# A change to a kernel

A Trainium2 kernel in Tile for eight cores. Each change is traced through the code before it is run; then its result is given, and at the end why.

## The inputs

From the reference program:

~~~python
kernel_name = 'mk_prb_d2_jaxref_r8_9c1601'
~~~

The reference program's inputs, by name, type and shape, before any split over the cores:

~~~text
L0_attn_hidden_states: bfloat16 [2, 1024, 256]
L0_attn_q_w: bfloat16 [256, 256]
L0_attn_q_b: bfloat16 [256]
L0_attn_k_w: bfloat16 [256, 256]
L0_attn_k_b: bfloat16 [256]
L0_attn_v_w: bfloat16 [256, 256]
L0_attn_v_b: bfloat16 [256]
L0_attn_o_w: bfloat16 [256, 256]
L0_attn_o_b: bfloat16 [256]
L0_ffn_W_up: bfloat16 [1024, 256]
L0_ffn_W_gate: bfloat16 [1024, 256]
L0_ffn_W_down: bfloat16 [256, 1024]
L1_attn_q_w: bfloat16 [256, 256]
L1_attn_k_w: bfloat16 [256, 256]
L1_attn_v_w: bfloat16 [256, 256]
L1_attn_q_b: bfloat16 [256]
L1_attn_k_b: bfloat16 [256]
L1_attn_v_b: bfloat16 [256]
L1_attn_out_w: bfloat16 [256, 256]
L1_attn_out_b: bfloat16 [256]
L1_ffn_SU_ug: bfloat16 [256]
L1_ffn_SU_dp: bfloat16 [1024]
L1_ffn_Wscale_ug: bfloat16 [2048]
L1_ffn_Wscale_dp: bfloat16 [256]
L1_ffn_W_up: bfloat16 [1024, 256]
L1_ffn_W_gate: bfloat16 [1024, 256]
L1_ffn_W_down: bfloat16 [256, 1024]
~~~

## The kernel

This version passes the check below. Parts that the changes do not touch are left out, as marked.

~~~python
import ml_dtypes
import numpy as np
from concourse import mybir
import concourse.bass as bass
AF = mybir.ActivationFunctionType
OP = mybir.AluOpType
AX = mybir.AxisListType
BF = mybir.dt.bfloat16
F32 = mybir.dt.float32
ALL = ("core_a", "core_b", "hbm")
GROUPS = [list(range(8))]
def input_shard_spec():
# ... lines 13 to 21 left out
def _hadamard(n):
    h = np.ones((1, 1), np.float32)
    while h.shape[0] < n:
        h = np.block([[h, h], [h, -h]])
    return h.astype(np.float32)
def kernel(tc, ins, outs):
    nc = tc.nc
    V, S, G, PE, SP = nc.vector, nc.scalar, nc.gpsimd, nc.tensor, nc.sync
# ... lines 30 to 39 left out
            for d in range(16):
                sel[16 * (4 * jp + c) + d, jp, 32 * c + d] = 1.0
    cst_b = nc.inline_tensor(np.concatenate([blk, h128, -h128, sel.reshape(128, 256)], 1).astype(ml_dtypes.bfloat16), name="cst_b")
    inv = 1.0 / 10000.0 ** (np.arange(0, 16, 2, dtype=np.float32) / 16)
    ang = np.arange(1024, dtype=np.float32)[None, :] * inv[p % 8][:, None].astype(np.float32)
    sgn = np.where(p % 16 < 8, -1.0, 1.0)[:, None]
    rope = np.zeros((128, 4, 2, 256), np.float32)
    rope[:, :, 0, :] = np.cos(ang).reshape(128, 4, 256)
    rope[:, :, 1, :] = (np.sin(ang) * sgn).reshape(128, 4, 256)
    rope_d = nc.inline_tensor(rope.transpose(1, 0, 2, 3).copy(), name="rope_tab")
    ET = mybir.EngineType
    with tc.sbuf_pool(name="sb", bufs=1) as sb, \
            tc.manual_schedule(engines={ET.PE, ET.Activation, ET.DVE, ET.Pool, ET.SP}):
        def T(shape, dt, name):
            return sb.tile(shape, dt, name=name)
        def mm(o, l, r, first, last=False):
            PE.matmul(o, lhsT=l, rhs=r, start=first, stop=last, skip_group_check=True)
        def fl(ap):
            return ap.rearrange("p a b -> p (a b)")
        gshape = {"easum": [128, 8, 3], "e0": [128, 8, 8, 32], "e2u": [128, 8, 256], "e2g": [128, 8, 256],
                  "ekv": [128, 8, 34], "e2b": [128, 8, 256], "e1": [128, 12, 8, 32], "e3a": [128, 8, 512], "ek0": [128, 8, 256],
                  "ev": [128, 8, 512], "ek1": [128, 8, 256], "e3b": [128, 8, 256], "fin0": [128, 8, 256],
                  "fin1": [128, 8, 256], "fin2": [128, 8, 256]}
        gat = {n: T(sh, F32 if n in ("easum", "ekv") else BF, n) for n, sh in gshape.items()}
        cctx = tc.collective(replica_groups=GROUPS, shared_outs=[t[:] for t in gat.values()], sems=len(gat))
        cc = cctx.__enter__()
        gsem = dict(zip(gat, cc.sems))
        def bcast(n, src, pat="R p f -> S p R f", dst=None):
            dst = gat[n][:] if dst is None else dst
            cc.remote_dma_broadcast_einops(dst, src, remote_sem=gsem[n], repeat=pat)
            cc.wait_inc(gsem[n], 16, acquire=[dst])
        u0 = T([128, 3, 256], BF, "u0")
        SP.dma_start(out=u0[:, 0, :], in_=ins["L0_ffn_W_up"][:, :])
        SP.dma_start(out=u0[:, 1, :], in_=ins["L0_ffn_W_gate"][:, :])
        SP.dma_start(out=u0[:, 2, :].rearrange("p (t e) -> p t e", t=2),
                     in_=ins["L0_ffn_W_down"][:, :].rearrange("(t p) e -> p t e", p=128))
        ca = T([128, 256], BF, "ca")
        SP.dma_start(out=ca[:], in_=cst_a[:, :])
        wn0 = T([128, 256], BF, "wn0")
        x = T([128, 2, 256], BF, "x")
        SP.dma_start(out=x[:], in_=ins["L0_attn_hidden_states"][0, :, :].rearrange("(t p) d -> p t d", p=128))
        for i, n in enumerate(("q", "k", "v", "o")):
            (SP, SP, G, G)[i].dma_start(out=wn0[32 * i:32 * i + 32, :], in_=ins[f"L0_attn_{n}_w"][:, :])
        cbm = T([128, 640], BF, "cbm")
        ident, nident = ca[:, 0:128], ca[:, 128:256]
        mask, had, nhad = cbm[:, 0:128], cbm[:, 128:256], cbm[:, 256:384]
        rowb = T([128, 8, 256], BF, "rowb")
        V.memset(rowb[:], 0.0)
        rows = {}
        for i, n in enumerate(("L0_attn_k_b", "L0_attn_v_b", "L0_attn_q_b", "L0_attn_o_b", "L1_attn_k_b",
                               "L1_attn_v_b", "L1_attn_q_b", "L1_attn_out_b")):
            rows[n] = rowb[:, i, :]
        def row_dma(n):
            SP.dma_start(out=rows[n][0:1, :], in_=ins[n][:].unsqueeze(0))
        wn1 = T([128, 256], BF, "wn1")
        for i, n in enumerate(("q", "k", "v", "out")):
            SP.dma_start(out=wn1[32 * i:32 * i + 32, :], in_=ins[f"L1_attn_{n}_w"][:, :])
        for n in ("L0_attn_k_b", "L0_attn_v_b", "L0_attn_q_b"):
            row_dma(n)
        u1 = T([128, 2, 256], BF, "u1")
        brA = T([12, 128], BF, "brA")
        SP.dma_start(out=cbm[:], in_=cst_b[:, :])
        SP.dma_start(out=brA[2:4, :], in_=ins["L1_ffn_SU_ug"][:].rearrange("(t p) -> t p", t=2))
        SP.dma_start(out=brA[4:12, :], in_=ins["L1_ffn_SU_dp"][:].rearrange("(t p) -> t p", t=8))
        SP.dma_start(out=u1[:, 0, :], in_=ins["L1_ffn_W_up"][:, :])
        SP.dma_start(out=u1[:, 1, :], in_=ins["L1_ffn_W_gate"][:, :])
        for n in ("L0_attn_o_b", "L1_attn_k_b", "L1_attn_q_b", "L1_attn_v_b"):
            row_dma(n)
        pid_sp = SP.partition_id()
        cs = T([128, 2, 256], F32, "cs")
        pos = SP.snap(pid_sp % 4)
        SP.dma_start(out=cs[:].unsqueeze(0).rearrange("a p b c -> p a b c"),
                     in_=rope_d[bass.ds(pos, 1), :, :, :].rearrange("a p b c -> p a b c"))
        d1 = T([32, 1024], BF, "d1")
        SP.dma_start(out=d1[:], in_=ins["L1_ffn_W_down"][:, :])
        dsc = T([32, 1], BF, "dsc")
        SP.dma_start(out=dsc[:], in_=ins["L1_ffn_Wscale_dp"][:].unsqueeze(1))
        row_dma("L1_attn_out_b")
        wrm = T([128, 512], BF, "wrm")
        V.memset(wrm[:], 0.0)
# ... lines 120 to 125 stand in the diff
        V.memset(onesf[:], 1.0)
        pwr = T([128, 2], F32, "pwr")
        V.memset(pwr[:], -0.5)
        epsc = T([128, 1], F32, "epsc")
        V.memset(epsc[:], 1e-6)
        va = T([128, 2, 2, 130], BF, "va")
        V.memset(va[:, :, :, 128:130], 1.0)
        pid_v = V.partition_id()
        b4 = V.snap((pid_v // 4) * 4)
        dum = T([128, 1], F32, "dum")
        S.activation(dum[:], epsc[:], AF.Exp)
        psa = tc.psum_pool(name="psa", bufs=1)
        pa = psa.__enter__()
        nps = [0]
        def PS(bank, shape, dt, name):
            nps[0] += 1
            return pa.tile(shape, dt, name=name, tag=f"p{nps[0]}", bufs=1, offset=2048 * bank)
        def warm(n, cols=512, bank=7):
            w = PS(bank, [128, 512], F32, "w")
            for _ in range(n):
                mm(w[:, 0:cols], wrm[:, 0:128], wrm[:, 0:cols], True, True)
        asum = T([128, 3], F32, "asum")
        ajunk = T([128, 3, 256], BF, "ajunk")
        for i in range(3):
            S.activation(ajunk[:, i, :], u0[:, i, :], AF.Abs, accum_out=asum[:, i:i + 1])
        easum = gat["easum"]
        bcast("easum", asum[:])
        ln = {}
        def ln_stat(src, tag, t):
            if t == 0:
# ... lines 156 to 162 stand in the diff
        def ln_apply(src, tag):
            mv, _, rs = ln[tag]
            xn = T([128, 2, 256], BF, f"xn{tag}")
# ... lines 166 to 178 stand in the diff
            PE.transpose(pw0[:, kt, :], wn0[:, 128 * kt:128 * kt + 128], ident)
        wt0 = T([128, 256], BF, "wt0")
        S.copy(wt0[:], fl(pw0[:]))
# ... lines 182 to 188 stand in the diff
        tsum = T([128, 3], F32, "tsum")
        V.tensor_reduce(tsum[:], pas[:].rearrange("p (r c) -> p c r", c=3), AX.X, OP.add)
        scl = T([128, 3], F32, "scl")
        V.tensor_scalar(scl[:], tsum[:], 1.0 / 262144.0, 1e-8, OP.mult, OP.add)
        thr = T([128, 2, 3], F32, "thr")
        V.tensor_scalar(thr[:, 0, :], scl[:], 0.5, None, OP.mult)
        V.tensor_scalar(thr[:, 1, :], scl[:], -0.5, None, OP.mult)
        hs0 = thr[:, 0, 0:1]
        tq = T([128, 3, 2, 256], BF, "tq")
        wt2 = T([128, 3, 256], BF, "wt2")
        qps = {}
        def quant_a(i, bank):
            V.tensor_scalar(tq[:, i, 0, :], u0[:, i, :], thr[:, 0, i:i + 1], None, OP.is_gt)
            V.tensor_scalar(tq[:, i, 1, :], u0[:, i, :], thr[:, 1, i:i + 1], None, OP.is_lt)
            pw2 = qps[i] = PS(bank, [128, 2, 128], F32, "pw2")
            for h in range(2):
                mm(pw2[:, h, :], tq[:, i, 0, 128 * h:128 * h + 128], ident, h == 0)
                mm(pw2[:, h, :], tq[:, i, 1, 128 * h:128 * h + 128], nident, False, True)
        def quant_b(i):
            S.copy(wt2[:, i, :], fl(qps[i][:]))
# ... lines 209 to 218 stand in the diff
        e2 = [gat["e2u"][:].rearrange("p r (k c) -> p r k c", k=2), gat["e2g"][:].rearrange("p r (k c) -> p r k c", k=2)]
        e2b = gat["e2b"]
        pid_g = G.partition_id()
        wsc = ins["L1_ffn_Wscale_ug"][:].rearrange("(a r p) -> a r p", a=2, r=8)
        G.dma_start(out=brA[0:2, :].unsqueeze(1), in_=wsc[:, bass.ds(pid_g, 1), :])
        warm(2)
        h0 = T([128, 8, 256], BF, "h0")
        th = T([128, 4, 512], BF, "th")
        ta = T([128, 4, 512], BF, "ta")
        gg = T([128, 4, 512], BF, "gg")
        def ffn0_mm(i, fp, bank):
            pf = PS(bank, [128, 2, 256], F32, "pf")
            for f in range(2):
# ... lines 232 to 245 stand in the diff
        kp = T([128, 2, 256], BF, "kp")
        for t in range(2):
            mm(pk[t][:], ones[:, 0:128], rows["L0_attn_k_b"], True)
            for kt in range(2):
                mm(pk[t][:], xt0[:, kt, 128 * t:128 * t + 128], e0v[:, kt, 1, :], False, kt == 1)
            S.activation(mk[:, t, :], pk[t][:], AF.Relu, scale=-1.0)
            S.activation(mk[:, t, :], mk[:, t, :], AF.Exp, scale=-1.0)
            V.scalar_tensor_tensor(kp[:, t, :], pk[t][:], 0.0, mk[:, t, :], OP.max, OP.add)
        for t in range(2):
            mm(pv0[:, t, :], ones[:, 0:128], rows["L0_attn_v_b"], t == 0)
            for kt in range(2):
                mm(pv0[:, t, :], xt0[:, kt, 128 * t:128 * t + 128], e0v[:, kt, 2, :], False, kt == 1)
# ... lines 258 to 264 stand in the diff
        for t in range(2):
            for m in range(2):
                mm(pc[:, m, :], kp[:, t, 128 * m:128 * m + 128], va[:, t, m, :], m == 0 and t == 0, t == 1)
        kvm = T([128, 2, 128], F32, "kvm")
        V.tensor_tensor(kvm[:], pc[:, :, 0:128], mask.unsqueeze(1).to_broadcast([128, 2, 128]), OP.mult)
        kvs = T([128, 2, 17], F32, "kvs")
        V.tensor_copy(kvs[:, :, 16:17], pc[:, :, 128:129])
# ... lines 272 to 300 stand in the diff
        pcb = PS(7, [128, 12], BF, "pcb")
        PE.transpose(pcb[:], brA[:], ident[0:12, 0:12])
        cb = T([128, 12], F32, "cb")
        S.copy(cb[:], pcb[:])
        su_ug, su_dp = cb[:, 2:4], cb[:, 4:12]
        du = T([128, 2, 128], BF, "du")
        for i in range(2):
# ... lines 308 to 322 stand in the diff
        for t in range(2):
# ... lines 324 to 367 stand in the diff
                mm(pu1[:, 2 * i + kt, :], u1[:, i, 128 * kt:128 * kt + 128], du[:, i, :], i == 0 and kt == 0, True)
# ... lines 369 to 379 stand in the diff
                mm(ph1[:, :, k2, :], nhad if (k2 == 1 and kt == 1) else had, utv[:, :, kt, :], k2 == 0 and kt == 0, kt == 1)
        wt3 = T([128, 2, 2, 128], BF, "wt3")
        for k2 in range(2):
            S.activation(wt3[:, :, k2, :], ph1[:, :, k2, :], AF.Copy, scale=su_ug[:, k2:k2 + 1])
# ... lines 384 to 408 stand in the diff
            ra = sb.tile([128, 2, 256], F32, name="ra", tag="ra", bufs=2)
            V.tensor_tensor(ra[:], pp[:], cs[:], OP.mult)
            V.tensor_tensor(dst[:, m, :], ra[:, 0, :], ra[:, 1, :], OP.add)
        qm = T([128, 2, 2, 2, 128], BF, "qm")
# ... lines 413 to 447 stand in the diff
        def kcopy(m):
            V.tensor_copy(kb[m][:].rearrange("p r t c -> p r (t c)"), ek[m][:, bass.ds(b4, 4), :])
        def vcopy():
# ... lines 451 to 467 stand in the diff
            h = f // 2
            if f % 2 == 0:
                pus[h] = PS(7, [128, 2, 256], F32, "pu")
            for kt in range(2):
                mm(pus[h][:, f % 2, :], e3av[:, f, 0, kt, :], xt1[:, kt, :], kt == 0 and f % 2 == 0, kt == 1)
            if f % 2 == 1:
                V.tensor_tensor(h1[:, 2 * h:2 * h + 2, :], gt1[:, 2 * h:2 * h + 2, :], pus[h][:], OP.mult)
        def down_hadamard():
            wb = T([128, 256], F32, "wb")
            src, dst = wa, wb
            for g in (1, 2, 4):
                sv = src[:].rearrange("p (a b c) -> p a b c", b=2, c=32 * g)
                dv = dst[:].rearrange("p (a b c) -> p a b c", b=2, c=32 * g)
                V.tensor_tensor(dv[:, :, 0, :], sv[:, :, 0, :], sv[:, :, 1, :], OP.add)
                V.tensor_tensor(dv[:, :, 1, :], sv[:, :, 0, :], sv[:, :, 1, :], OP.subtract)
                src, dst = dst, src
            wt4 = T([128, 8, 32], BF, "wt4")
            V.tensor_tensor(wt4[:], src[:].rearrange("p (t c) -> p t c", t=8),
                            su_dp.unsqueeze(2).to_broadcast([128, 8, 32]), OP.mult)
            bcast("e3b", fl(wt4[:]))
        e3b = gat["e3b"]
        e3bv = e3b[:].rearrange("p r (t c) -> p r t c", t=8)
        def ffn1_down(i):
            nonlocal y1
            if i == 0:
                y1 = PS(6, [128, 2, 256], F32, "y1")
                for t in range(2):
                    mm(y1[:, t, :], ones[:, 0:128], rows["L1_attn_out_b"], t == 0)
                return
            f = i - 1
            for t in range(2):
                mm(y1[:, t, :], h1[:, f, 128 * t:128 * t + 128], e3bv[:, :, f, :], False)
# ... lines 500 to 506 stand in the diff
                mm(pq1[0][:, j, :], e1v[:, kt, 4 * j, 128:256], xt1[:, kt, :], False, kt == 1)
            if j == 1:
                ropes(qT, pq1[0], 1)
                qmask(1)
                kcopy(1)
        tiles = ((0, 128), (128, 64), (192, 64))
        chunks = [(ti, m, jp, kc) for ti in range(3) for m in range(2) for jp in range(2) for kc in range((4, 2, 2)[ti])]
        prs = [None] * 32
        po, ost = {}, {}
        onek = T([128, 32], BF, "onek")
        G.memset(onek[:], 1.0)
        wop = T([128, 4, 256], BF, "wop")
        selv = cbm[:, 384:640].rearrange("p (j c) -> p j c", j=2)
        def scores(ci):
            ti, m, jp, kc = chunks[ci]
            q0, qw = tiles[ti]
            nk = 256 // qw
            s = PS(2 * (ci % 2), [128, 2, nk, 2 * qw], F32, "s")
            for kk in range(nk):
                b = kc * nk + kk
                for j in range(2):
                    r0 = 32 * (2 * jp + j)
                    mm(s[:, j, kk, :], kb[m][r0:r0 + 32, b // 2, b % 2, :],
                       qm[r0:r0 + 32, m, q0 // 128, :, q0 % 128:q0 % 128 + qw], kk == 0, True)
            prs[ci] = sb.tile([128, 2, nk, 2, qw], BF, name="pr", tag="pr", bufs=7)
            S.activation(prs[ci][:].rearrange("p a b c d -> p (a b c d)"),
                         s[:].rearrange("p a b c -> p (a b c)"), AF.Exp, scale=0.25)
        def values(ci):
            ti, m, jp, kc = chunks[ci]
            qw = tiles[ti][1]
            nk = 256 // qw
            if ti < 2:
                if jp == 0 and kc == 0:
                    po[ti, m] = PS(4 + m, [128, 2, qw], F32, "po")
                o, z = po[ti, m][:, jp, :], None
            else:
                if kc == 0 and (m == 1 or jp == 0):
                    po[ti, m, jp] = PS((4, 4, 5, 7)[2 * m + jp], [128, 2, 2 - m, qw], F32, "po2")
                t = po[ti, m, 0 if m == 0 else jp]
                o, z = t[:, 0, jp * (1 - m), :], t[:, 1, jp * (1 - m), :]
            fresh = kc == 0 and (jp == 0 or (ti == 2 and m == 1))
            for kk in range(nk):
                b = kc * nk + kk
                last = b == 7
                for j in range(2):
                    for e in range(2):
                        c = 2 * j + e
                        mm(o[32 * c:32 * c + 32, :], vb[:, b, 8 * m + 4 * jp + c, :], prs[ci][:, j, kk, e, :],
                           fresh and kk == 0, last)
                if z is not None:
                    for j in range(2):
                        for e in range(2):
                            c = 2 * j + e
                            mm(z[32 * c:32 * c + 32, :], onek[:], prs[ci][:, j, kk, e, :], False, last)
        def norm_a(ti, m):
            o = T([128, 2, tiles[ti][1]], BF, f"oT{ti}{m}")
            V.tensor_copy(o[:], po[ti, m][:])
            ost[ti, m] = o
        def norm_b(ti, m):
            qw = tiles[ti][1]
            pt = PS(4 + m, [qw, 2, 4, 32], BF, "pto")
            for g in range(2):
                PE.transpose(pt[:, g, :, :].rearrange("p a b -> p (a b)"), ost[ti, m][:, g, :], ident)
            rz = T([qw, 2, 4], F32, f"rz{ti}{m}")
            V.reciprocal(rz[:], pt[:, :, :, 16])
            on = T([qw, 2, 4, 16], BF, f"on{ti}{m}")
            V.tensor_tensor(on[:], pt[:, :, :, 0:16], rz[:].unsqueeze(3).to_broadcast([qw, 2, 4, 16]), OP.mult)
            ost[ti, m] = on
        def norm_c(ti, m):
            qw = tiles[ti][1]
            pt = PS(4 + m, [128, qw], BF, "ptc")
            PE.transpose(pt[:], ost[ti, m][:].rearrange("p a b c -> p (a b c)"), ident[0:qw, 0:qw])
            ot = T([128, qw], BF, f"ot{ti}{m}")
            V.tensor_copy(ot[:], pt[:])
            ost[ti, m] = ot
        def yrows(ti):
            q0, qw = tiles[ti]
            return slice(q0 % 128, q0 % 128 + qw), q0 // 128
        def norm_d(ti, m):
            r, t = yrows(ti)
            mm(y1[r, t, :], ost[ti, m][:], e1v[:, m, 3, :], False, m == 1)
        def norm_z(m, jps):
            t = po[2, m, 0 if m == 0 else jps[0]]
            n = len(jps)
            rz = T([128, n, 64], F32, f"rzz{m}{jps[0]}")
            V.reciprocal(rz[:], t[:, 1, :, :])
            at = T([128, n, 64], BF, f"at{m}{jps[0]}")
            V.tensor_tensor(at[:], t[:, 0, :, :], rz[:], OP.mult)
            ost[2, m, jps[0]] = at
        def norm_y(m, jps):
            r, t = yrows(2)
            for i, jp in enumerate(jps):
                mm(y1[r, t, :], ost[2, m, jps[0]][:, i, :], wop[:, 2 * m + jp, :], False, m == 1 and jp == 1)
        def out_weights(m):
            pw = PS(7, [128, 2, 256], F32, "pwo")
            for jp in range(2):
                mm(pw[:, jp, :], selv[:, jp, :], e1v[:, m, 3, :], jp == 0, True)
            V.tensor_copy(wop[:, 2 * m:2 * m + 2, :], pw[:])
        def store(ti):
            r, t = yrows(ti)
            qw = tiles[ti][1]
            res = T([128, 256], BF, f"res{ti}")
            V.tensor_tensor(res[r, :], y1[r, t, :], x1[r, t, :], OP.add)
            f = gat[f"fin{ti}"]
# ... lines 611 to 652 stand in the diff
        norm_y(1, (1,))
        store(2)
        psa.__exit__(None, None, None)
        cctx.__exit__(None, None, None)
~~~

## The check

Each version is built for the chip and then run in the instruction-level simulator with its race detector on. The run must end, and the outputs must be finite and agree with the reference within bounds. A version can fail by a data race, a semaphore race, a deadlock, NaN or inf, wrong values, a read of memory that it has not written, or a refusal by the build. The simulator fills memory that was never written with NaN and refuses most reads of bytes that still belong to an earlier tile. Tile gives a tile its slot at its first write; tiles of one tag take their slots in the order in which the code first writes them, while other ready work may be reordered; a deadlock over slots is found when the kernel is built. The race detector takes semaphore waits and drains, with what follows from them, as order. Queue order serves between TensorE's matmuls and transposes, except in the row-tile case below; on another engine it does not order a compute instruction's write after an earlier compute instruction's read, whatever the distance. It also counts as data races, when nothing orders them, two engines on one PSUM bank and 32-partition quadrant, reads included; two matmuls from different row tiles of one tiling mode into one bank and quadrant; and two Pool instructions in which different Q7 cores both read or both write the same 16 partitions, the cores being counted from each operand's start partition. A wait on an engine's compute instruction covers its earlier compute instructions. Most reads of SBUF or PSUM bytes last written under another tensor's name are refused, padding included.

## Change 1, to the kernel above

~~~diff
--- before.py
+++ after.py
@@ -120,6 +120,8 @@
         ones = T([128, 256], BF, "ones")
         V.memset(ones[:], 0.0)
         V.memset(ones[0:1, :], 1.0)
+        V.memset(ones[32:33, :], 1.0)
+        V.memset(rows["L0_attn_q_b"][32:33, :], 1.0)
         rsw = T([128, 2, 256], BF, "rsw")
         V.memset(rsw[:], 0.0)
         onesf = T([128, 128], F32, "onesf")
@@ -156,7 +158,7 @@
                 ln[tag] = (T([128, 2, 2], F32, f"mv{tag}"), T([128, 2], F32, f"ve{tag}"), T([128, 2], F32, f"rs{tag}"))
             mv, ve, rs = ln[tag]
             st = T([128, 6], F32, f"st{tag}{t}")
-            V.bn_stats(out=st[:], in_=src[:, t, :])
+            V.bn_stats(out=st[:], in_=src[t])
             V.bn_aggr(out=mv[:, t, :], in_=st[:])
             V.tensor_scalar(ve[:, t:t + 1], mv[:, t, 1:2], 1e-5, None, OP.add)
             G.tensor_tensor(rs[:, t:t + 1], ve[:, t:t + 1], pwr[:, 0:1], OP.pow)
@@ -166,13 +168,14 @@
             xt = T([128, 2, 256], BF, f"xt{tag}")
             pt = [PS((3, 4)[kt], [128, 2, 128], BF, f"pt{tag}{kt}") for kt in range(2)]
             for t in range(2):
-                V.tensor_scalar(xn[:, t, :], src[:, t, :], mv[:, t, 0:1], rs[:, t:t + 1], OP.subtract, OP.mult)
+                V.tensor_scalar(xn[:, t, :], src[t], mv[:, t, 0:1], rs[:, t:t + 1], OP.subtract, OP.mult)
                 for kt in range(2):
                     PE.transpose(pt[kt][:, t, :], xn[:, t, 128 * kt:128 * kt + 128], ident)
             S.copy(xt[:, 0, :], fl(pt[0][:]))
             V.tensor_copy(xt[:, 1, :], fl(pt[1][:]))
             return xt
-        ln_stat(x, "0", 0)
+        xs = [x[:, t, :] for t in range(2)]
+        ln_stat(xs, "0", 0)
         warm(8)
         pw0 = PS(0, [128, 2, 128], BF, "pw0")
         for kt in range(2):
@@ -182,7 +185,7 @@
         e0 = gat["e0"]
         bcast("e0", wt0[:].rearrange("p (a c) -> p a c", c=32), "R p a c -> S p a R c")
         e0v = e0[:].rearrange("p (k m) r c -> p k m (r c)", k=2)
-        ln_stat(x, "0", 1)
+        ln_stat(xs, "0", 1)
         pas = PS(1, [128, 24], F32, "pas")
         mm(pas[:], onesf[:], fl(easum[:]), True, True)
         warm(5)
@@ -209,10 +212,24 @@
             bcast(("e2u", "e2g", "e2b")[i], wt2[:, i, :])
         quant_a(0, 2)
         quant_b(0)
-        xt0 = ln_apply(x, "0")
+        xt0 = ln_apply(xs, "0")
         quant_a(1, 5)
         quant_b(1)
         quant_a(2, 6)
+        quant_b(2)
+        par = T([128, 2], F32, "par")
+        pm = mask.rearrange("p (a b) -> p a b", b=32)
+        for e in range(2):
+            V.tensor_reduce(par[:, e:e + 1], pm[:, :, 16 * e:16 * e + 1].rearrange("p a b -> p (a b)"), AX.X, OP.max)
+        pw1 = PS(0, [128, 2, 128], BF, "pw1")
+        for kt in range(2):
+            PE.transpose(pw1[:, kt, :], wn1[:, 128 * kt:128 * kt + 128], ident)
+        wt1 = T([128, 2, 192], BF, "wt1")
+        S.copy(wt1[:, :, 0:128], pw1[:])
+        wsrc = pw1[:, :, 0:64].rearrange("p k (g a d) -> p k g a d", a=2, d=8)
+        wsv = wt1[:, :, 128:192].rearrange("p k (g a d) -> p k g a d", a=2, d=8)
+        for a in range(2):
+            S.copy(wsv[:, :, :, a, :], wsrc[:, :, :, 1 - a, :])
         vb = T([128, 8, 16, 32], BF, "vb")
         V.memset(vb[:, :, :, 16:32], 0.0)
         V.memset(vb[:, :, :, 16:17], 1.0)
@@ -232,14 +249,18 @@
                 for kt in range(2):
                     mm(pf[:, f, :], e2[i][:, 2 * fp + f, kt, :], xt0[:, kt, :], kt == 0 and f == 0, kt == 1)
             return pf
+        ups = {}
         def ffn0_up(fp, bank):
             pf = ffn0_mm(0, fp, bank)
             S.activation(th[:, fp, :], fl(pf[:]), AF.Tanh, scale=hs0)
-            V.scalar_tensor_tensor(ta[:, fp, :], th[:, fp, :], 1.0, fl(pf[:]), OP.add, OP.mult)
-        def ffn0_gate(fp, bank, eng):
+            ups[fp] = pf
+        def ffn0_ta(fp):
+            V.scalar_tensor_tensor(ta[:, fp, :], th[:, fp, :], 1.0, fl(ups[fp][:]), OP.add, OP.mult)
+        def ffn0_gate_a(fp, bank):
             pf = ffn0_mm(1, fp, bank)
             S.activation(gg[:, fp, :], fl(pf[:]), AF.Copy, scale=cprod[:])
-            eng.tensor_tensor(fl(h0[:, 2 * fp:2 * fp + 2, :]), ta[:, fp, :], gg[:, fp, :], OP.mult)
+        def ffn0_gate_b(fp):
+            V.tensor_tensor(fl(h0[:, 2 * fp:2 * fp + 2, :]), ta[:, fp, :], gg[:, fp, :], OP.mult)
         pk = [PS((1, 7)[t], [128, 256], F32, f"pk{t}") for t in range(2)]
         pv0 = PS(3, [128, 2, 256], F32, "pv0")
         mk = T([128, 2, 256], F32, "mk")
@@ -258,7 +279,6 @@
         S.copy(va[:, :, :, 0:128], pv0[:].rearrange("p t (m c) -> p t m c", m=2))
         cprod = T([128, 1], F32, "cprod")
         ffn0_up(0, 2)
-        quant_b(2)
         G.tensor_scalar(cprod[:], scl[:, 0:1], scl[:, 1:2], scl[:, 2:3], OP.mult, OP.mult)
         G.tensor_scalar(cprod[:], cprod[:], 0.5, None, OP.mult)
         pc = PS(1, [128, 2, 130], F32, "pc")
@@ -272,29 +292,24 @@
         V.tensor_reduce(kvs[:, :, 0:16], kvm[:].rearrange("p m (h e) -> p m e h", h=8), AX.X, OP.add)
         ekv = gat["ekv"]
         bcast("ekv", fl(kvs[:]))
+        ffn0_ta(0)
+        warm(1, 512, 6)
         ffn0_up(1, 0)
+        ffn0_ta(1)
         pq = PS(4, [128, 2, 256], F32, "pq")
         for m in range(2):
             mm(pq[:, m, :], rows["L0_attn_q_b"][:, 128 * m:128 * m + 128], ones[:, :], m == 0)
             for kt in range(2):
                 mm(pq[:, m, :], e0v[:, kt, 0, 128 * m:128 * m + 128], xt0[:, kt, :], False, kt == 1)
         mq = T([128, 2, 256], F32, "mq")
-        rq = T([128, 2, 256], F32, "rq")
         qp = T([128, 2, 256], BF, "qp")
-        S.activation(mq[:], pq[:], AF.Relu, scale=-1.0)
+        S.activation(mq[:], pq[:], AF.Relu, scale=-1.0, bias=onesf[:, 0:1])
         S.activation(mq[:], mq[:], AF.Exp, scale=-1.0)
-        S.activation(rq[:], pq[:], AF.Relu)
-        G.tensor_tensor(fl(qp[:]), fl(rq[:]), fl(mq[:]), OP.add)
-        pw1 = PS(6, [128, 2, 128], BF, "pw1")
-        for kt in range(2):
-            PE.transpose(pw1[:, kt, :], wn1[:, 128 * kt:128 * kt + 128], ident)
+        G.tensor_tensor(fl(qp[:]), fl(pq[:]), fl(mq[:]), OP.max)
+        warm(1, 512, 6)
         ffn0_up(2, 5)
-        wt1 = T([128, 2, 192], BF, "wt1")
-        S.copy(wt1[:, :, 0:128], pw1[:])
-        wsrc = pw1[:, :, 0:64].rearrange("p k (g a d) -> p k g a d", a=2, d=8)
-        wsv = wt1[:, :, 128:192].rearrange("p k (g a d) -> p k g a d", a=2, d=8)
-        for a in range(2):
-            S.copy(wsv[:, :, :, a, :], wsrc[:, :, :, 1 - a, :])
+        ffn0_ta(2)
+        warm(1, 512, 6)
         e1 = gat["e1"]
         e1v = e1[:].rearrange("p (k m) r c -> p k m (r c)", k=2)
         bcast("e1", wt1[:].rearrange("p a (m c) -> p (a m) c", c=32), "R p a c -> S p a R c")
@@ -308,15 +323,21 @@
             G.tensor_scalar(du[:, i, :], ident, cb[:, i:i + 1], (1.0 / 32.0, 1.0 / 16.0)[i], OP.mult, OP.mult)
         dscf = T([32, 1], F32, "dscf")
         G.tensor_scalar(dscf[:], dsc[:], 1.0 / 32.0, None, OP.mult)
-        d1s = T([32, 1024], BF, "d1s")
+        dd = T([32, 32], BF, "dd")
+        G.tensor_scalar(dd[:], ident[0:32, 0:32], dscf[:], None, OP.mult)
         ffn0_up(3, 3)
-        ffn0_gate(0, 2, V)
+        warm(1, 512, 6)
+        ffn0_gate_a(0, 2)
+        ffn0_gate_a(1, 0)
+        ffn0_gate_a(2, 5)
+        warm(1, 512, 6)
         kvt = T([128, 34], F32, "kvt")
         V.tensor_reduce(kvt[:], ekv[:, bass.ds(b4, 4), :].rearrange("p r f -> p f r"), AX.X, OP.add)
         kbd = T([128, 2, 8, 17], BF, "kbd")
         V.tensor_tensor(kbd[:], mask.rearrange("p (h e) -> p h e", h=8)[:, :, 0].unsqueeze(1).unsqueeze(3).to_broadcast([128, 2, 8, 17]),
                         kvt[:].rearrange("p (m f) -> p m f", m=2).unsqueeze(2).to_broadcast([128, 2, 8, 17]), OP.mult)
-        ffn0_gate(1, 0, V)
+        ffn0_ta(3)
+        ffn0_gate_b(0)
         an = T([128, 2, 256], BF, "an")
         rz0 = T([128, 2, 16], F32, "rz0")
         pn = []
@@ -324,44 +345,33 @@
             pn.append(PS((1, 4)[t], [128, 16, 17], F32, f"pn{t}"))
             for m in range(2):
                 mm(pn[t][:, 8 * m:8 * m + 8, :], qp[:, m, 128 * t:128 * t + 128], kbd[:, m, :, :], m == 0, True)
-        ffn0_gate(2, 5, V)
-        y0 = PS(6, [128, 2, 256], F32, "y0")
-        for t in range(2):
-            mm(y0[:, t, :], ones[:, 0:128], rows["L0_attn_o_b"], t == 0)
-            mm(y0[:, t, :], ident, x[:, t, :], False)
+        ffn0_gate_a(3, 3)
+        y0 = [PS((6, 7)[t], [128, 256], F32, f"y0{t}") for t in range(2)]
+        for t in range(2):
+            mm(y0[t][:], ones[:, 0:128], rows["L0_attn_o_b"], True)
+            mm(y0[t][:], ident, x[:, t, :], False)
+        def ffn0_down(fs, ts=(0, 1)):
+            for f in fs:
+                for t in ts:
+                    mm(y0[t][:], h0[:, f, 128 * t:128 * t + 128], e2b[:, f, :], False, f == 7)
         for t in range(2):
             V.tensor_scalar(rz0[:, t, :], pn[t][:, :, 16], 1e-6, None, OP.add)
+        ffn0_gate_b(1)
         for t in range(2):
             V.reciprocal(rz0[:, t, :], rz0[:, t, :])
         for t in range(2):
             V.tensor_tensor(an[:, t, :].rearrange("p (h e) -> p h e", h=16), pn[t][:, :, 0:16],
                             rz0[:, t, :].unsqueeze(2).to_broadcast([128, 16, 16]), OP.mult)
-        ffn0_gate(3, 3, V)
-        for f in range(2):
-            for t in range(2):
-                mm(y0[:, t, :], h0[:, f, 128 * t:128 * t + 128], e2b[:, f, :], False)
+        ffn0_down(range(2))
         pat = PS(1, [128, 2, 256], BF, "pat")
         for t in range(2):
             for m in range(2):
                 PE.transpose(pat[:, m, 128 * t:128 * t + 128], an[:, t, 128 * m:128 * m + 128], ident)
+        ffn0_gate_b(2)
+        ffn0_gate_b(3)
         at0 = T([128, 2, 256], BF, "at0")
-        S.copy(at0[:], pat[:])
-        for f in range(2, 6):
-            for t in range(2):
-                mm(y0[:, t, :], h0[:, f, 128 * t:128 * t + 128], e2b[:, f, :], False)
-        for t in range(2):
-            for m in range(2):
-                mm(y0[:, t, :], at0[:, m, 128 * t:128 * t + 128], e0v[:, m, 3, :], False)
-        for t in range(2):
-            for f in range(6, 8):
-                mm(y0[:, t, :], h0[:, f, 128 * t:128 * t + 128], e2b[:, f, :], False, f == 7)
-        G.tensor_scalar(d1s[:], d1[:], dscf[:], None, OP.mult)
-        for i, n in enumerate(("L1_attn_k_b", "L1_attn_q_b")):
-            for a in range(2):
-                G.tensor_copy(rsw[0:1, i, :].rearrange("p (g a d) -> p g a d", a=2, d=8)[:, :, a, :],
-                              rows[n][0:1, :].rearrange("p (g a d) -> p g a d", a=2, d=8)[:, :, 1 - a, :])
-        ln_stat(y0, "1", 0)
-        ln_stat(y0, "1", 1)
+        V.tensor_copy(at0[:], pat[:])
+        ffn0_down(range(2, 4))
         pu1 = PS(0, [128, 4, 128], F32, "pu1")
         for i in range(2):
             for kt in range(2):
@@ -369,11 +379,10 @@
         ut = T([128, 4, 128], BF, "ut")
         S.copy(ut[:], pu1[:])
         utv = ut[:].rearrange("p (i k) c -> p i k c", i=2)
-        pd1 = PS(1, [128, 8, 32], BF, "pd1")
-        for t in range(8):
-            PE.transpose(pd1[:, t, :], d1s[:, 128 * t:128 * t + 128], ident[0:32, 0:32])
-        dt_ = T([128, 256], BF, "dt_")
-        S.copy(dt_[:], fl(pd1[:]))
+        ffn0_down(range(4, 8))
+        for t in range(2):
+            for m in range(2):
+                mm(y0[t][:], at0[:, m, 128 * t:128 * t + 128], e0v[:, m, 3, :], False, m == 1)
         ph1 = PS(2, [128, 2, 2, 128], F32, "ph1")
         for k2 in range(2):
             for kt in range(2):
@@ -384,25 +393,42 @@
         e3a = gat["e3a"]
         e3av = e3a[:].rearrange("p r (i k c) -> p r i k c", i=2, k=2)
         bcast("e3a", wt3[:].rearrange("p a b c -> p (a b c)"))
-        ph2 = PS(5, [128, 256], F32, "ph2")
+        for i, n in enumerate(("L1_attn_k_b", "L1_attn_q_b")):
+            for a in range(2):
+                G.tensor_copy(rsw[0:1, i, :].rearrange("p (g a d) -> p g a d", a=2, d=8)[:, :, a, :],
+                              rows[n][0:1, :].rearrange("p (g a d) -> p g a d", a=2, d=8)[:, :, 1 - a, :])
+        ys = [y0[t][:] for t in range(2)]
+        ln_stat(ys, "1", 0)
+        ln_stat(ys, "1", 1)
+        pd1 = PS(5, [128, 8, 32], F32, "pd1")
+        for t in range(8):
+            mm(pd1[:, t, :], d1[:, 128 * t:128 * t + 128], dd[:], t == 0, True)
+        dt_ = T([128, 256], BF, "dt_")
+        S.copy(dt_[:], fl(pd1[:]))
+        ph2 = PS(1, [128, 256], F32, "ph2")
         mm(ph2[:], had, dt_[:], True, True)
         wa = T([128, 256], F32, "wa")
         S.copy(wa[:], ph2[:])
-        warm(4)
-        par = T([128, 2], F32, "par")
-        pm = mask.rearrange("p (a b) -> p a b", b=32)
-        for e in range(2):
-            V.tensor_reduce(par[:, e:e + 1], pm[:, :, 16 * e:16 * e + 1].rearrange("p a b -> p (a b)"), AX.X, OP.max)
+        warm(4, 512, 0)
         x1 = T([128, 2, 256], F32, "x1")
-        xt1 = ln_apply(y0, "1")
+        pk0 = PS(0, [128, 2, 256], F32, "pk0")
+        pq0 = PS(2, [128, 2, 256], F32, "pq0")
+        pv = PS(1, [128, 2, 256], F32, "pv")
+        proj_b(pk0, 1, "L1_attn_k_b", 0)
+        proj_b(pq0, 0, "L1_attn_q_b", 0)
+        for t in range(2):
+            mm(pv[:, t, :], ones[:, 0:128], rows["L1_attn_v_b"], t == 0)
+        xt1 = ln_apply(ys, "1")
         kT = T([128, 2, 256], BF, "kT")
         qT = T([128, 2, 256], BF, "qT")
         ek = [gat["ek0"], gat["ek1"]]
         ev = gat["ev"]
-        def proj(pp, mi, n, m):
+        def proj_b(pp, mi, n, m):
             bs = (rows[n], rsw[:, 1 - mi, :])
+            for j in range(2):
+                mm(pp[:, j, :], bs[j][:, 128 * m:128 * m + 128], ones[:, :], j == 0)
+        def proj(pp, mi, m):
             for j, mm_ in enumerate((mi, mi + 4)):
-                mm(pp[:, j, :], bs[j][:, 128 * m:128 * m + 128], ones[:, :], j == 0)
                 for kt in range(2):
                     mm(pp[:, j, :], e1v[:, kt, mm_, 128 * m:128 * m + 128], xt1[:, kt, :], False, kt == 1)
         def ropes(dst, pp, m):
@@ -413,35 +439,36 @@
         def qmask(m):
             for e in range(2):
                 V.tensor_scalar(qm[:, m, :, e, :], qT[:, m, :].rearrange("p (t c) -> p t c", t=2), par[:, e:e + 1], None, OP.mult)
-        S.copy(x1[:], y0[:])
-        pk0 = PS(0, [128, 2, 256], F32, "pk0")
-        proj(pk0, 1, "L1_attn_k_b", 0)
+        for t in range(2):
+            S.copy(x1[:, t, :], y0[t][:])
+        proj(pk0, 1, 0)
         ropes(kT, pk0, 0)
         bcast("ek0", kT[:, 0, :])
-        pv = PS(1, [128, 2, 256], F32, "pv")
-        for t in range(2):
-            mm(pv[:, t, :], ones[:, 0:128], rows["L1_attn_v_b"], t == 0)
+        proj(pq0, 0, 0)
+        for t in range(2):
             for kt in range(2):
                 mm(pv[:, t, :], xt1[:, kt, 128 * t:128 * t + 128], e1v[:, kt, 2, :], False, kt == 1)
         vn = T([128, 2, 256], BF, "vn")
         S.copy(vn[:], pv[:])
-        ev = gat["ev"]
         bcast("ev", fl(vn[:]))
-        pq0 = PS(2, [128, 2, 256], F32, "pq0")
-        proj(pq0, 0, "L1_attn_q_b", 0)
+        pk1 = PS(0, [128, 2, 256], F32, "pk1")
+        proj_b(pk1, 1, "L1_attn_k_b", 1)
+        proj(pk1, 1, 1)
         ropes(qT, pq0, 0)
         qmask(0)
+        ropes(kT, pk1, 1)
+        bcast("ek1", kT[:, 1, :])
         h1 = T([128, 8, 256], BF, "h1")
         th1 = T([128, 8, 256], BF, "th1")
         gt1 = T([128, 8, 256], BF, "gt1")
-        pgs = []
+        pgs = {}
         def ffn1_gate(h, bank):
             pf = PS(bank, [128, 2, 256], F32, "pg")
             for f in range(2):
                 for kt in range(2):
                     mm(pf[:, f, :], e3av[:, 2 * h + f, 1, kt, :], xt1[:, kt, :], kt == 0 and f == 0, kt == 1)
             S.activation(fl(th1[:, 2 * h:2 * h + 2, :]), fl(pf[:]), AF.Tanh, scale=0.5)
-            pgs.append(pf)
+            pgs[h] = pf
         def ffn1_silu(h):
             V.scalar_tensor_tensor(fl(gt1[:, 2 * h:2 * h + 2, :]), fl(th1[:, 2 * h:2 * h + 2, :]), 1.0, fl(pgs[h][:]), OP.add, OP.mult)
         kb = [T([128, 4, 2, 128], BF, f"kb{m}") for m in range(2)]
@@ -451,17 +478,9 @@
             for t in range(2):
                 V.tensor_copy(vb[:].rearrange("p (r t) h c -> p r t h c", t=2)[:, :, t, :, 0:16],
                               ev[:, bass.ds(b4, 4), 256 * t:256 * t + 256].rearrange("p r (h c) -> p r h c", h=16))
-        ffn1_gate(0, 3)
-        ffn1_gate(1, 6)
-        ffn1_silu(0)
+        for g in (1, 2, 0, 3):
+            ffn1_gate(g, 4 + g)
         kcopy(0)
-        ffn1_silu(1)
-        pk1 = PS(4, [128, 2, 256], F32, "pk1")
-        proj(pk1, 1, "L1_attn_k_b", 1)
-        ffn1_gate(2, 5)
-        ffn1_gate(3, 7)
-        ropes(kT, pk1, 1)
-        bcast("ek1", kT[:, 1, :])
         y1 = None
         pus = [None] * 4
         def ffn1_up(f):
@@ -500,7 +519,7 @@
         pq1 = [None]
         def q1(j):
             if j == 0:
-                pq1[0] = PS(7, [128, 2, 256], F32, "pq1")
+                pq1[0] = PS(5, [128, 2, 256], F32, "pq1")
             bs = (rows["L1_attn_q_b"], rsw[:, 1, :])
             mm(pq1[0][:, j, :], bs[j][:, 128:256], ones[:, :], j == 0)
             for kt in range(2):
@@ -611,42 +630,44 @@
             bcast(f"fin{ti}", res[r, :], dst=f[r, :, :])
             SP.dma_start(out=of.rearrange("(r t p) d -> t p r d", t=256 // qw, p=qw)[tiles[ti][0] // qw], in_=f[r, :, :])
         side = {i: [] for i in range(34)}
-        side[0] += [lambda: ffn1_silu(2), lambda: ffn1_silu(3)]
-        side[3] += [lambda: q1(0), lambda: q1(1)]
+        side[0] += [lambda: ffn1_silu(1), lambda: ffn1_silu(2)]
+        side[1].append(lambda: q1(0))
+        side[2] += [lambda: ffn1_silu(0), lambda: ffn1_silu(3)]
+        side[3].append(lambda: q1(1))
         side[5].append(down_hadamard)
         for f in range(8):
             side[7 + 2 * (f // 2)].append(lambda f=f: ffn1_up(f))
         for i in range(9):
             side[15 + 2 * (i // 2)].append(lambda i=i: ffn1_down(i))
         for c0, ti, m in ((10, 0, 0), (18, 0, 1), (22, 1, 0), (26, 1, 1)):
-            for d, fn in ((0, norm_a), (1, norm_b), (3, norm_c)):
+            for d, fn in ((0, norm_a), (1, norm_b), (3 - ti, norm_c)):
                 side[c0 + d].append(lambda fn=fn, ti=ti, m=m: fn(ti, m))
-        side[17].append(lambda: out_weights(0))
-        side[19].append(lambda: out_weights(1))
+        side[25].append(lambda: out_weights(0))
+        side[27].append(lambda: out_weights(1))
         side[23] += [lambda: norm_d(0, 0), lambda: norm_d(0, 1), lambda: store(0)]
-        side[31] += [lambda: norm_d(1, 0), lambda: norm_d(1, 1), lambda: store(1), lambda: norm_z(0, (0, 1))]
+        side[29] += [lambda: norm_d(1, 0), lambda: norm_d(1, 1), lambda: store(1)]
+        side[30].append(lambda: norm_z(0, (0, 1)))
         done = 0
         for ci in range(32):
             scores(ci)
             if ci == 2:
                 vcopy()
-            if ci % 2 == 0 and ci >= 4:
-                while done < ci - 1:
+            if (ci % 2 == 0 and ci >= 4) or ci == 31:
+                while done < (31 if ci == 31 else ci - 1):
                     values(done)
+                    if done == 29:
+                        norm_z(1, (0,))
                     done += 1
-            if ci % 2 == 1 and 2 < ci < 29:
+            if ci % 2 == 1 and 2 < ci < 25:
                 busy = 7 <= ci <= 23
                 warm(1, 256 if busy else 512, 6 if ci < 15 else 7)
                 if not busy:
                     warm(1, 256, 6 if ci < 15 else 7)
-            elif ci < 6:
+            elif ci == 2:
                 warm(2, 384, 6)
             for fn in side[ci]:
                 fn()
-        for ci in range(done, 32):
-            values(ci)
-            if ci == 29:
-                norm_z(1, (0,))
+        values(31)
         norm_y(0, (0, 1))
         norm_y(1, (0,))
         norm_z(1, (1,))
~~~

### Trace

1. The hunks in order.
 - Constants: `ones[32:33, :]` and row 32 of `rows["L0_attn_q_b"]` become 1.0.
 - `ln_stat` and `ln_apply` take a list, `src[t]`, and `xs` replaces `x`.
 - `quant_b(2)`, `par`, `pw1` (bank 6 to bank 0) and `wt1` move early.
 - `ffn0_up` splits off `ffn0_ta`. `ffn0_gate` becomes `ffn0_gate_a` and `ffn0_gate_b`.
 - `rq` goes. `mq` gets `bias=onesf[:, 0:1]`, and `qp` is made by `G.tensor_tensor(fl(qp[:]), fl(pq[:]), fl(mq[:]), OP.max)`.
 - `warm(1, 512, 6)` calls appear.
 - `d1s` is replaced by `dd` [32, 32]. `pd1` becomes F32 in bank 5, and `ph2` moves to bank 1.
 - `y0` becomes two tiles in banks 6 and 7, with `ffn0_down`.
 - `proj` splits into `proj_b` (bias) and `proj`. `pk0`, `pq0` and `pv` are allocated before `ln_apply`.
 - `pk1` moves to bank 0, the gate banks change, `pgs` becomes a dict, and `pq1` moves to bank 5.
 - The `side` schedule and the values loop change.

2. Row 32 of the constants. Are the operands legal, and do the other users of `ones` keep their sums? Both memsets start at partition 32 and cover one partition in SBUF. `V.memset(rowb[:], 0.0)` comes earlier on the same engine, and Tile tracks that write-after-write. The row DMA for q_b writes only `[0:1, :]`.
 - Every bias matmul contracts over 128 partitions. For `L0_attn_k_b`, row 32 of `rowb` is 0 against 1 in `ones`, which adds 0.
 - For `L0_attn_q_b`, `lhsT` row 32 is 1 and `ones` row 32 is 1, so `pq` holds q + 1.
 - `rsw` is zero in row 32, and so are the L1 rows.
 Only q0 shifts.

3. The arithmetic of the feature map. The old form is relu(q) + exp(-relu(-q)).
 - The new `mq` is Relu(-(q+1) + 1) = relu(-q), then Exp with scale -1 gives exp(min(q, 0)).
 - At q = 2, max(3, 1) = 3 and the old form gives 2 + 1 = 3.
 - At q = -1, max(0, 0.368) = 0.368 and the old form gives 0.368.
 - At q = 0 both give 1.
 The values agree. `onesf` is fp32 and memset to 1.0, so the bias operand is written.

4. The operands of that instruction. `pq = PS(4, [128, 2, 256], F32, "pq")`, and `PS` returns `pa.tile(...)` with `pa = psa.__enter__()` from `tc.psum_pool`. So `fl(pq[:])` is a PSUM access pattern at bank 4. The engine is `G`, bound by `V, S, G, PE, SP = nc.vector, nc.scalar, nc.gpsimd, nc.tensor, nc.sync`. Is some copy in between?
 - The old lines had one: `S.activation(rq[:], pq[:], AF.Relu)` put the data into SBUF tile `rq`, and `G` added `rq` and `mq`, both from SBUF.
 - The change deletes `rq` and hands `pq` to `G` directly.
 The Trainium skill's page on PSUM states that GpSimd has no PSUM read or write port, and that a GpSimd op with a PSUM operand fails the compiler back end's verifier. The engine is named explicitly, so this is not an engine-agnostic op that could be routed elsewhere. The instruction is illegal on every schedule.

5. The other Pool instructions that are changed or added.
 - `G.tensor_scalar(dd[:], ident[0:32, 0:32], dscf[:], None, OP.mult)` reads `ca`, which is SBUF, with a [32, 1] scalar from SBUF, and writes SBUF.
 - The `rsw` copies read `rowb`.
 - `ffn0_gate_b` is now always on `V`.
 These are legal, and only the `qp` line touches PSUM.

6. The early `pw1` in bank 0. `pw0` was in bank 0 and is read by `S.copy(wt0[:], ...)` beforehand. `ffn0_up(1, 0)` writes bank 0 after `wt1` is copied out. `wn1` is loaded by SP DMAs that are issued before. `par` reads `mask`, which is in `cbm` and also loaded earlier in the text. Writer and reader are both in program order, so nothing precedes its data.

7. The FFN0 split. `ups[0]` is bank 2 and is read by `ffn0_ta(0)` before `ffn0_gate_a(0, 2)` is written. `ups[1]` is bank 0, read by `ffn0_ta(1)` before `ffn0_gate_a(1, 0)`. `ups[2]` is bank 5, read before `ffn0_gate_a(2, 5)`. `ups[3]` is bank 3, with `ffn0_ta(3)` before `ffn0_gate_a(3, 3)`.
 - `cprod` is computed by `G` before the first gate.
 - `gate_b(0)` and `gate_b(1)` come before `ffn0_down(range(2))` reads f = 0 and 1; `gate_b(2)` and `gate_b(3)` come before f = 2 to 7.

8. The accumulation of `y0`. `mm(y0[t][:], ones..., True)` starts each bank's group once, and every later matmul has start False. The contributions are bias, x, h0 for f = 0..7 and at0 for m = 0, 1, which is the old set in another order. The early stop flag at f == 7 has no effect on hardware, by the skill's PSUM page. `pcb` at bank 7 is read by `S.copy(cb[:], pcb[:])` before `y0[1]` takes that bank.

9. The `pd1` product. `lhsT=d1[:, 128t:128t+128]` is [32, 128] and `rhs=dd` is diagonal [32, 32]. The product is d1 transposed, scaled per column by dscf, which matches the old scaled transpose.

10. The order of names around `proj_b`. In the after-text, `proj_b(pk0, 1, "L1_attn_k_b", 0)` stands before `xt1 = ln_apply(ys, "1")`, while `def proj_b(pp, mi, n, m):` stands after `ev = gat["ev"]`. Can the earlier call find the name?
 - Both lines are in the body of `kernel`, so `proj_b` is one local of that function, assigned only when its `def` runs.
 - No hunk line binds it earlier, and the old text has only `proj`, so nothing unseen has reason to bind it.
 The call raises UnboundLocalError while the kernel is traced. This too stops the build, whatever happens on the chip.

11. The remaining places. The gates are called as (1, 5), (2, 6), (0, 4), (3, 7). Silu 1 and 2 run at ci 0, silu 0 and 3 at ci 2. `q1(0)` at ci 1 takes bank 5 after silu(1) has read it. In the values loop, at ci = 31 `done` runs through 30 and then `values(31)` follows, so each index runs once. `norm_z(1, (0,))` follows `done == 29`. `prs` has 7 buffers: at even ci, scores ci is issued with values done through ci - 3 - at ci = 6, 4..6 after done = 3 - so at most about 5 are live. No fault appears here.

12. Weighing. Two faults each stop the kernel before it can run: the Pool instruction reading PSUM tile `pq`, and the call to `proj_b` ahead of its `def`. Both are certain on every schedule. The Pool read comes first in the text; if the verifier only acts after tracing, the unbound name is met first. Either way no data is ever computed, and the result is a kernel that does not build. The forecast is a refusal by the build.

Verdict before the run: the build refuses it (chance of passing: 2 in 100).

### Result

The version was refused by the build.

~~~text
AssertionError: tensor_tensor on nc.gpsimd: max with in0 dt.float32, in1 dt.float32 and out dt.bfloat16 has no Pool-engine datapath: with a floating-point out the Pool engine runs only pow, or add, subtract and mult on floating-point inputs (neuron-cc: NCC_IBIR766 "the Pool engine only supports pow/add/subtract/mult for float TensorTensor", or NCC_IXCG966 / NCC_IXCG083 when in0 is a 32- or 64-bit integer); use nc.vector.tensor_tensor
~~~

## Trying a fix

The message refuses a `tensor_tensor` on `nc.gpsimd`: `max`, both inputs float32, output bfloat16. The only such line is `G.tensor_tensor(fl(qp[:]), fl(pq[:]), fl(mq[:]), OP.max)`, which the change put in place of an `add`. The Pool engine has no float `max` in `tensor_tensor`; step 4 found the same line illegal for another reason, the PSUM operand `pq`. Keeping the fused `max` therefore needs an engine that has `max` and reads PSUM. VectorE does both, with `pq` as its only PSUM tensor and `mq` in SBUF; a copy of `pq` into SBUF would leave the Pool refusal. The refusal came before the fault of step 10 was reached: `proj_b(pk0, 1, "L1_attn_k_b", 0)` runs before its `def`. The `def` has to stand above `pk0`; its `rows`, `rsw`, `ones` and `mm` are bound there.

~~~diff
--- before.py
+++ after.py
@@ -306,5 +306,5 @@
         S.activation(mq[:], pq[:], AF.Relu, scale=-1.0, bias=onesf[:, 0:1])
         S.activation(mq[:], mq[:], AF.Exp, scale=-1.0)
-        G.tensor_tensor(fl(qp[:]), fl(pq[:]), fl(mq[:]), OP.max)
+        V.tensor_tensor(fl(qp[:]), fl(pq[:]), fl(mq[:]), OP.max)
         warm(1, 512, 6)
         ffn0_up(2, 5)
@@ -412,4 +412,8 @@
         warm(4, 512, 0)
         x1 = T([128, 2, 256], F32, "x1")
+        def proj_b(pp, mi, n, m):
+            bs = (rows[n], rsw[:, 1 - mi, :])
+            for j in range(2):
+                mm(pp[:, j, :], bs[j][:, 128 * m:128 * m + 128], ones[:, :], j == 0)
         pk0 = PS(0, [128, 2, 256], F32, "pk0")
         pq0 = PS(2, [128, 2, 256], F32, "pq0")
@@ -424,8 +428,4 @@
         ek = [gat["ek0"], gat["ek1"]]
         ev = gat["ev"]
-        def proj_b(pp, mi, n, m):
-            bs = (rows[n], rsw[:, 1 - mi, :])
-            for j in range(2):
-                mm(pp[:, j, :], bs[j][:, 128 * m:128 * m + 128], ones[:, :], j == 0)
         def proj(pp, mi, m):
             for j, mm_ in enumerate((mi, mi + 4)):
~~~

VectorE can take `max` of one PSUM and one SBUF operand into bfloat16, and `proj_b` is bound before both its early and its late calls. The `max` now sits in the VectorE queue between `ffn0_ta(1)` and `ffn0_ta(2)`; its producers come earlier in the text, so no cycle arises. The printed bank reuse, including banks 0, 5, 6 and 7, reads each tile before its successor is written. The left-out lines and a fault hidden behind the refusal remain the risk. Chance of passing: 84 in 100.

The patched version passed the check.

The run confirms that the two mends together cure the build refusal and that the outputs agree; the patched version was not run on a chip. Neither hunk was run alone, so the move of `proj_b` rests on the code. The fused `max` and the early bias calls stay. What it gives up is Pool doing this work beside VectorE. Moving the early calls below the `def` was another place to mend. The `def` had to stand above the first call of `proj_b`, not above the line that makes `pk0`. The tiles of `warm` are an exception to what was said of the bank reuse: nothing reads them.

## Why change 1 failed

The rule comes from the message: with a floating-point output, a Pool `tensor_tensor` runs only pow, or add, subtract and mult on floating-point inputs. The rule on operands, from the Trainium skill's PSUM page, is separate: GpSimd cannot access PSUM. Before the change the line met both, because it was an add and `rq` had carried `pq` into SBUF.

The second fault has Python's rule: a nested function is a local name, unbound until its `def` runs. The old `proj` was called only below its `def`.

On a chip. The build refuses this version, so no program exists and nothing reaches a chip.

The trace in hindsight. The forecast was right, with the refused line found in step 4, but for its PSUM operand; the message names `max` on floats. Step 5 went through the Pool instructions without testing the operation against the dtypes.

Step 11 is false: "values done through ci - 3 - at ci = 6, 4..6 after done = 3". When scores(6) is issued, `done` is 3, so values ran through 2 and indices 3..6, four buffers, are live. The peak of 5 is at ci = 4, below 7.

Step 12 left open which fault comes first; the message settles it: the `qp` line. Step 10's early call of `proj_b` is real from the code, but no run showed it by itself. The patched version has `def proj_b` before the calls.

To carry over. When a change gives a Pool `tensor_tensor` a new operation or a new operand, check the operation against its input and output dtypes, then check that no operand lies in PSUM, which holds for every Pool instruction. When calls to a nested function are moved up, check that its `def` still comes first.
